# State-space scan layer beside a gated feed-forward with ternary-quantized weights

A Trainium2 kernel in raw Bass, and a series of changes to it. Each change is traced through the code, then its result is given.

The kernel adds to each token of four 512-token sequences the product of the output of a state-space scan branch and the output, passed through `ACT.Silu`, of a gated feed-forward branch. Every compute engine first follows the list `START`: it prepares the first sequence and quantizes the feed-forward weights as twelve 512-column chunks, which pass through four-slot bf16 buffers laid over `yacc`, `tf`, `src` and `res`. Then `sequence` runs for each of the four sequences, in four tiles of 128 tokens, the middle two sequences inside `Fori` loops. In each tile the tensor engine issues scan items and feed-forward matmuls, the vector engine and Pool prepare `src` rows and gather results, and ScalarE evaluates the activations. Semaphores with cumulative counts order the engines, and also order instructions of one engine where a later one needs an earlier one to be complete.

## The inputs

The reference program's inputs, by name, type and shape:

~~~text
L0_attn_hidden_states: float32 [4, 512, 256]
L0_attn_in_proj_w: float32 [1344, 256]
L0_attn_conv_w: float32 [768, 4]
L0_attn_conv_b: float32 [768]
L0_attn_dt_bias: float32 [64]
L0_attn_A_log: float32 [64]
L0_attn_D: float32 [64]
L0_attn_norm_w: float32 [512]
L0_attn_out_proj_w: float32 [256, 512]
L0_ffn_w_gate_up: float32 [2048, 256]
L0_ffn_w_proj: float32 [256, 1024]
~~~

## The kernel

This version passes the check below. Parts that the changes do not touch are left out, as marked.

~~~python
from contextlib import ExitStack
import numpy as np
import concourse.bass as bass
from concourse import mybir
F32 = mybir.dt.float32
F16 = mybir.dt.float16
BF16 = mybir.dt.bfloat16
ALU = mybir.AluOpType
ACT = mybir.ActivationFunctionType
P = 128
BATCH, SEQ, DM = 4, 512, 256
TPB = SEQ // P
TILES = BATCH * TPB
DIN, HEADS, STATE, TAPS = 512, 64, 128, 4
HD = DIN // HEADS
CONV = DIN + 2 * STATE
NCH = CONV // P
CB, CC = NCH - 2, NCH - 1
PROJ = DIN + CONV + HEADS
KT = DM // P
HID = 4 * DM
HALVES = HID // 512
HT = HID // P
GROUP = 64
EPS = 1e-5
EPS32 = float(np.finfo(np.float32).eps)
SIZES = [64, 32, 16, 8, 4, 2, 1]
LV = len(SIZES)
NSEG = LV + 1
SEG_END, SEG_START = LV - 1, LV
E_ALL, E_ONE = NSEG, NSEG + 1
ROUNDS = (NSEG + 2) // 2
DECAYS = range(2), range(2, 4), range(4, ROUNDS)
XS2 = 2.0 ** 11
HS2 = 2.0 ** 10
_e = np.linspace(0.0, 1.0, 20001)[1:]
_z = _e / (2.0 + _e)
LOG1P = [float(c) for c in np.polynomial.polynomial.Polynomial.fit(_z * _z, np.log1p(_e) / _z, 5).convert().coef]
NQ = KT * 2 * HALVES + HT // 2
QR = 4
ITEMS = [[("level", l) for l in range(LV)] + [("off", 0)] * (i > 0) + [("state", 0)] * (i < TPB - 1)
         for i in range(TPB)]
FLAT = [(i, kind, l) for i in range(TPB) for kind, l in ITEMS[i]]
POOL_PRE = {2, 4}
N_ITEMS = len(FLAT)
def is_pre(kind, l):
    return kind == "state" or (kind == "level" and l < LV - 1)
def on_pool(kind, l):
    return kind == "level" and l in POOL_PRE
FIRST_OF = [sum(len(x) for x in ITEMS[:i]) for i in range(TPB + 1)]
PRE_AT = [sum(is_pre(k, l) for _, k, l in FLAT[:n]) for n in range(N_ITEMS + 1)]
PREP_AT = [sum(is_pre(k, l) and on_pool(k, l) for _, k, l in FLAT[:n]) for n in range(N_ITEMS + 1)]
PREV_AT = [PRE_AT[n] - PREP_AT[n] for n in range(N_ITEMS + 1)]
POST_AT = [sum(k != "state" for _, k, _ in FLAT[:n]) for n in range(N_ITEMS + 1)]
ST_AT = [sum(k == "state" for _, k, _ in FLAT[:n]) for n in range(N_ITEMS + 1)]
ITEM_OF_PRE = [n for n in range(N_ITEMS) if is_pre(FLAT[n][1], FLAT[n][2])]
N_PREP, N_PREV, N_POST, N_ST = PREP_AT[-1], PREV_AT[-1], POST_AT[-1], ST_AT[-1]
XR, TR = 4, 5
TURN_H, DOWN = 1, 3
GATE_UP = 2
TURN_Y, MAMBA = [5, 4, 4, 4], [6, 5, 5, 5]
CB_NEXT = 5
SIDE, SHARES = 4, 5
FRONT = {(0, 0): [("turn_x", 0)], (0, 1): [("dt", 0)], (0, 2): [("gate", 0)], (0, 3): [("gate", 1), ("gate", 2)],
         (0, 4): [("gate", 3)],
         (1, 0): [("conv", 0)], (1, 1): [("conv", 1)], (1, 2): [("decays", 0)], (1, 3): [("decays", 1)],
         (1, 4): [("decays", 2)],
         (2, 0): [("conv", 2)], (2, 2): [("conv", 3)],
         (3, 0): [("conv", 4)], (3, 1): [("conv", 5)], (3, 2): [("back_x", 0), ("back_x", 1)], (3, 3): [("back_x", 2)],
         (3, 4): [("back_x", 3), ("back_b", 0)]}
def before(kind, i):
    return sum(part == kind for (tile, _), parts in FRONT.items() if tile < i for part, _ in parts)
START = [("turn_x", 0), ("dt", 0), ("gate", 0), ("gate", 1), ("weights", 0), ("gate", 2), ("gate", 3),
         ("weights", 1), ("conv", 0), ("weights", 2), ("conv", 1), ("weights", 3), ("conv", 2), ("weights", 4),
         ("conv", 3), ("weights", 5), ("conv", 4), ("weights", 6), ("conv", 5), ("weights", 7), ("back_x", 0),
         ("back_x", 1), ("weights", 8), ("back_x", 2), ("back_x", 3), ("weights", 9), ("back_b", 0), ("weights", 10),
         ("decays", 0), ("weights", 11), ("decays", 1), ("decays", 2)]
WF_IN = "wf_even_in", "wf_odd_in"
WEIGHTS_AHEAD = 3
assert [k for part, k in START if part == "weights"] == list(range(NQ))
DT_STEPS = 12
def user_before(n, ring, uses):
    if n >= ring:
        return 0, n - ring
    return 1, max(m for m in range(uses) if m % ring == n % ring)
def constants():
    k = np.arange(P)[:, None]
    r = np.arange(P)[None, :]
    seg, blk = [], []
    for s in SIZES[:-1]:
        even = (r // s) % 2 == 0
# ... lines 92 to 97 left out
N_CONST = P * (1 + NSEG + 1 + LV)
def build(nc, x_in, wi_in, wo_in, wf_in, cw_in, cb_in, dtb_in, alog_in, d_in, nw_in, const_in, out):
    with ExitStack() as ctx:
        def sb(name, shape, dt=F32):
            return ctx.enter_context(nc.sbuf_tensor(name, shape, dt))
        def sem(name):
            return ctx.enter_context(nc.semaphore(name))
        bank = [ctx.enter_context(nc.psum_tensor(f"bank{i}", [P, 512], F32)) for i in range(8)]
        GB, UB = bank[0], bank[1]
        SCAN = [bank[2], bank[3]]
        TB = [bank[4], bank[5]]
        MB, OB = bank[6], bank[7]
# ... lines 110 to 122 left out
        def segm(k):
            return cst[:, P * (1 + k):P * (2 + k)]
# ... lines 125 to 161 left out
        hgv = sb("hgv", [P, 1])
        hgr = sb("hgr", [P, 2])
        tf = sb("tf", [P, 2, 512])
        gjunk = sb("gjunk", [P, P])
        hh = sb("hh", [P, 2, HID])
        h, hn = hh[:, 0, :], hh[:, 1, :]
        hss = sb("hss", [P, 1])
        hv = sb("hv", [P, 1])
        hr = sb("hr", [P, 1])
        hhiT = sb("hhiT", [P, HID], F16)
        hloT = sb("hloT", [P, HID], F16)
        wstage = hh[:].rearrange("p a (b c) -> p (a b) c", c=512)
        wabs, wscale, wpos, wneg = (
            buf[:].rearrange("p a c -> p (a c)")[:, 0:QR * 256].bitcast(BF16).rearrange("p (b c) -> p b c", c=512)
            for buf in (yacc, tf, src, res))
        dden = dneg
        fout = sb("fout", [P, 2, DM])
        names = """x0_in xr_in wi_in wo_in wf_even_in wf_odd_in small_in ident_in const_in
            groups_set mhalf_set aexp aneg_set wo_scaled
            q_cast q_abs q_sum q_scale q_pos q_neg q_dir q_hat q_diff q_done
            ln_stats ln_step ln_vareps ln_rstd ln_xn
            xnT_ps xnT_sb xhi_sb xlo_sb
            dt_ps dt_raw dt_neg dt_exp dt_step
            gate_ps gate_silu
            conv_ps conv_a conv_b conv_c conv_d conv_out
            xnat_ps xnat_sb
            seg_ps seg_exp one_exp g_ps bnat_ps bnat_sb g_diag g_masked xdt_sb coef_sb y_init
            pre_v pre_p item_ps post y_add state_decay state_new
            gu_ps ffn_silu ffn_h h_sumsq h_var h_rstd h_norm
            hT_ps hhi_sb hlo_sb ffn_ps ffn_out
            hg_sb hg_sumsq hg_var hg_rstd hgT_ps hgT_sb mamba_ps mamba_out
            out_ready out_stored""".split()
        s = {n: sem(n) for n in names}
        def heads(ap):
            return ap.rearrange("p (h q) -> p h q", q=HD)
# ... lines 197 to 204 left out
        def spread(ap):
            return ap.unsqueeze(2).to_broadcast([P, HEADS, HD])
        def at_tile(buf, t):
            return buf[:, t, :] if isinstance(t, int) else buf[:, bass.ds(t, 1), :].rearrange("p o n -> p (o n)")
# ... lines 209 to 214 left out
        def _(sp):
            def bcast(v):
                return v.rearrange("(o n) -> o n", o=1).to_broadcast([P, HEADS])
            xr = x_in.rearrange("(t p) d -> p t d", p=P)
            sp.dma_start(xall[:, 0:TPB, :], xr[:, 0:TPB, :]).then_inc(s["x0_in"], 16)
            sp.dma_start(ident, const_in[:, 0:P]).then_inc(s["ident_in"], 16)
            sp.dma_start(wi[:], wi_in.rearrange("(k p) n -> p k n", p=P)).then_inc(s["wi_in"], 16)
            sp.dma_start(dtb[:], bcast(dtb_in)).then_inc(s["small_in"], 16)
            sp.dma_start(aneg[:], bcast(alog_in)).then_inc(s["small_in"], 16)
            sp.dma_start(convw[:], cw_in.rearrange("(c p) k -> p c k", p=P)).then_inc(s["small_in"], 16)
            sp.dma_start(convb[:], cb_in).then_inc(s["small_in"], 16)
            sp.dma_start(normw[:], nw_in).then_inc(s["small_in"], 16)
            sp.dma_start(dskip[:], bcast(d_in)).then_inc(s["small_in"], 16)
            for r in range(2):
                sp.dma_start(wstage[:, 2 * r:2 * r + 2, :], wf_in[:, 2 * r:2 * r + 2, :])\
                    .then_inc(s[WF_IN[r % 2]], 16)
            sp.dma_start(cst[:, P:N_CONST], const_in[:, P:N_CONST]).then_inc(s["const_in"], 16)
            for r in range(2, NQ // 2):
                j = 2 * r % QR
                sp.wait_ge(s["q_abs"], 2 * r + 2 - QR)
                sp.dma_start(wstage[:, j:j + 2, :], wf_in[:, 2 * r:2 * r + 2, :])\
                    .then_inc(s[WF_IN[r % 2]], 16)
            sp.dma_start(wo[:], wo_in.rearrange("(k p) n -> p k n", p=P)).then_inc(s["wo_in"], 16)
            sp.dma_start(xall[:, TPB:TILES, :], xr[:, TPB:TILES, :]).then_inc(s["xr_in"], 16)
            with sp.Fori(0, TILES) as t:
                sp.wait_ge(s["out_ready"], t + 1)
                sp.dma_start(out[bass.ds(t * P, P), :], at_tile(xall, t)).then_inc(s["out_stored"], 16)
            sp.wait_ge(s["out_stored"], 16 * TILES)
        @block.tensor
        def _(pe):
            mm = nc.tensor.matmul
            def front_a(bb):
                pe.wait_ge(s["ln_xn"], bb * TPB + TPB)
                for k in range(KT):
                    for i in range(TPB):
                        last = nc.tensor.transpose(TB[k][:, P * i:P * (i + 1)], xn[:, i, P * k:P * (k + 1)], ident)
                    last.then_inc(s["xnT_ps"], 1)
# ... lines 252 to 258 left out
            def front_gate(bb, i):
                if i >= 2:
                    pe.wait_ge(s["gate_silu"], bb * TPB + i - 1)
                for k in range(KT):
                    last = mm(bank[i % 2][:], xnT[:, k, P * i:P * (i + 1)], wi[:, k, 0:DIN],
                              start=k == 0, stop=k == KT - 1)
                last.then_inc(s["gate_ps"], 1)
            def channels(bb, c):
                if c >= 2:
                    pe.wait_ge(s["conv_d"], bb * NCH + c - 1)
                for k in range(KT):
                    last = mm(bank[c % 2][:], wi[:, k, DIN + P * c:DIN + P * (c + 1)], xnT[:, k, :],
                              start=k == 0, stop=k == KT - 1)
                last.then_inc(s["conv_ps"], 1)
            def back_x(bb, i):
                if i >= 2:
                    pe.wait_ge(s["xnat_sb"], bb * TPB + i - 1)
# ... lines 276 to 278 left out
            def back_b(bb):
                pe.wait_ge(s["xnat_sb"], bb * TPB + TPB - 1)
                for i in range(TPB):
                    last = nc.tensor.transpose(TB[0][:, P * i:P * (i + 1)], xcT[:, CB, P * i:P * (i + 1)], ident)
                last.then_inc(s["bnat_ps"], 1)
            def exponents(bb, rounds):
                da = da_all[:].rearrange("p i h -> p (i h)")
                for r in rounds:
                    if r >= 2:
                        pe.wait_ge(s["seg_exp"], bb * ROUNDS + r - 1)
                    for k in range(2 * r, min(2 * r + 2, NSEG + 1)):
                        n = TPB * HEADS * (k - 2 * r)
                        last = mm(TB[r % 2][:, n:n + TPB * HEADS], segm(k) if k < NSEG else ones, da,
                                  start=True, stop=True)
                    last.then_inc(s["seg_ps"], 1)
            def prepare(b, i):
                mm(OB[:, 0:P], xcT[:, CB, P * i:P * (i + 1)], xcT[:, CC, P * i:P * (i + 1)], start=True, stop=True)\
                    .then_inc(s["g_ps"], 1)
            def gate_up(b, i, q):
                if q == 1:
                    pe.wait_ge(s["ffn_h"], b * 2 * TPB + 2 * i + 1)
                for part, (dst, c0) in enumerate(((GB, 0), (UB, HALVES))):
                    n = 0
                    for half in (xhi, xlo):
                        for k in range(KT):
                            last = mm(dst[:], tokens(half, k, (b % 2) * SEQ + P * i, P), wq[:, 2 * HALVES * k + c0 + q, :],
                                      start=n == 0, stop=n == 2 * KT - 1)
                            n += 1
                last.then_inc(s["gu_ps"], 1)
# ... lines 308 to 383 left out
                    elif part == "back_x":
                        back_x(bb, k)
                    elif part == "back_b":
                        back_b(bb)
            def sequence(b, first, more):
                for i in range(TPB):
                    t = b * TPB + i
                    lo, hi = FIRST_OF[i], FIRST_OF[i + 1]
                    tail = i > 0 or not first
                    if i == 0:
                        pe.wait_ge(s["conv_d"], b * NCH + NCH)
                    elif i == 1 and more:
                        pe.wait_ge(s["gate_silu"], (b + 1) * TPB + before("gate", 1))
                    elif more:
                        pe.wait_ge(s["conv_d"], (b + 1) * NCH + before("conv", i))
                    else:
                        pe.wait_ge(s["ffn_h"], t * 2)
                    gate_up(b, i, 0)
                    for n in range(lo, hi):
                        scan_item(b, n, first)
                        if n == lo + TURN_H and tail:
                            if i == 0:
                                pe.wait_ge(s["bnat_sb"], b + 1)
                            elif i == 1 and more:
                                pe.wait_ge(s["xlo_sb"], (b + 2) * KT)
                            elif i == 2 and more:
                                pe.wait_ge(s["seg_exp"], (b + 2) * ROUNDS)
                            turn_h(t - 1)
                        if n == lo + DOWN and tail:
                            pe.wait_ge(s["g_masked"], t + 1)
                            ffn_down(t - 1)
                        if n == lo + GATE_UP:
                            gate_up(b, i, 1)
                        if n == lo + TURN_Y[i] and tail:
                            if i == 0 and more:
                                side(b + 1, 0, 1, first)
                                pe.wait_ge(s["xlo_sb"], (b + 2) * KT)
                            turn_y(t - 1)
                        if n == lo + MAMBA[i] and tail:
                            if i == 0 and more:
                                pe.wait_ge(s["dt_raw"], b + 2)
                            elif i > 1 or not first:
                                pe.wait_ge(s["mamba_out"], t - 1)
                            elif more:
                                pe.wait_ge(s["dt_raw"], 2)
                            mamba_down(t - 1)
                        if more and 0 <= n - lo - SIDE < SHARES - 1 and not (i == 0 and tail and n == lo + TURN_Y[0]):
                            side(b + 1, i, n - lo - SIDE, first)
                        if n == lo + CB_NEXT and i < TPB - 1:
                            if tail:
                                pe.wait_ge(s["ffn_out"], t)
                            else:
                                pe.wait_ge(s["g_masked"], 1)
                            prepare(b, i + 1)
                    if more:
                        side(b + 1, i, SHARES - 1, first)
                if more:
                    pe.wait_ge(s["ffn_out"], (b + 1) * TPB - 1)
                    pe.wait_ge(s["conv_out"], (b + 2) * NCH)
                    prepare(b + 1, 0)
            def weights(c):
                pe.wait_ge(s["q_abs"], c + 1)
                if c >= 2:
                    pe.wait_ge(s["q_scale"], c - 1)
                mm(SCAN[c % 2][:], groups[:], wabs[:, c % QR, :], start=True, stop=True).then_inc(s["q_sum"], 1)
            pe.wait_ge(s["ident_in"], 16)
            for part, k in START:
# ... lines 451 to 461 left out
                elif part == "conv":
                    if k == 0:
                        pe.wait_ge(s["gate_silu"], TPB)
                    channels(0, k)
                elif part == "back_x":
# ... lines 467 to 473 left out
                elif part == "decays":
# ... lines 475 to 478 left out
                    exponents(0, DECAYS[k])
            pe.wait_ge(s["conv_out"], NCH)
            prepare(0, 0)
            pe.wait_ge(s["q_done"], NQ)
            pe.wait_ge(s["wo_scaled"], DIN // P)
            sequence(0, True, True)
            with pe.Fori(1, BATCH - 1) as b:
# ... lines 486 to 494 left out
        def _(act):
            def run(out_ap, in_ap, func, name, **kw):
                nc.scalar.activation(out_ap, in_ap, func, **kw).then_inc(s[name], 1)
            def front_a(bb):
                for k in range(KT):
                    act.wait_ge(s["xnT_ps"], bb * KT + k + 1)
                    run(xnT[:, k, :], TB[k][:], ACT.Copy, "xnT_sb")
                for k in range(KT):
                    run(tokens(xhi, k, (bb % 2) * SEQ, SEQ), TB[k][:], ACT.Copy, "xhi_sb", scale=XS2)
# ... lines 504 to 521 left out
            def back_b(bb):
                act.wait_ge(s["bnat_ps"], bb + 1)
                run(bnat[:].rearrange("p i n -> p (i n)"), TB[0][:], ACT.Copy, "bnat_sb")
            def exponents(bb, rounds):
                for r in rounds:
                    n = min(2, NSEG + 1 - 2 * r)
                    act.wait_ge(s["seg_ps"], bb * ROUNDS + r + 1)
                    run(at_expo(bb, 2 * r, n), TB[r % 2][:, 0:n * TPB * HEADS].rearrange(
                        "p (k i h) -> p k i h", i=TPB, h=HEADS), ACT.Exp, "seg_exp")
                if r == ROUNDS - 1:
                    run(at_expo(bb, E_ONE, 1), da_all[:].unsqueeze(1), ACT.Exp, "one_exp")
            def half(b, i, q):
                t = b * TPB + i
                act.wait_ge(s["gu_ps"], t * 2 + q + 1)
                run(tf[:, q, :], GB[:], ACT.Silu, "ffn_silu", scale=1.0 / XS2)
            def norm_h(b, i):
                t = b * TPB + i
                act.wait_ge(s["ffn_h"], t * 2 + 2)
                run(hn, h, ACT.Square, "h_sumsq", accum_out=hss[:])
                act.wait_ge(s["h_sumsq"], t + 1)
                k = XS2 / HS2
                run(hv[:], hss[:], ACT.Copy, "h_var", scale=k * k / HID / XS2 ** 2, bias=EPS32 * k * k)
            def scale_h(b, i):
                t = b * TPB + i
                act.wait_ge(s["h_rstd"], t + 1)
                run(hn, h, ACT.Copy, "h_norm", scale=hr[:])
            def split_h(t):
                for g in range(2):
                    act.wait_ge(s["hT_ps"], t * 2 + g + 1)
                    run(hhiT[:, 512 * g:512 * (g + 1)], TB[g][:], ACT.Copy, "hhi_sb")
            def norm_y(t):
                act.wait_ge(s["hg_sb"], t + 1)
                run(hgT[:], hg[:], ACT.Square, "hg_sumsq", accum_out=hgss[:])
                act.wait_ge(s["hg_sumsq"], t + 1)
                run(hgv[:], hgss[:], ACT.Copy, "hg_var", scale=1.0 / DIN, bias=EPS)
            def ffn_out(t, i, behind):
                act.wait_ge(s["ffn_ps"], t + 1)
                if behind:
                    act.wait_ge(s["out_ready"], t - 1)
                run(fout[:, i % 2, :], OB[:, 0:DM], ACT.Silu, "ffn_out", scale=1.0 / HS2)
            def turn_y(t):
                act.wait_ge(s["hgT_ps"], t + 1)
                run(hgT[:], TB[0][:], ACT.Copy, "hgT_sb")
            def side(bb, i, j):
                for part, k in FRONT.get((i, j), []):
# ... lines 567 to 574 left out
                    elif part == "back_x":
                        if k == 0:
                            act.wait_ge(s["y_init"], bb * TPB)
                        back_x(bb, k)
                    elif part == "back_b":
# ... lines 580 to 582 left out
                    if part == "back_x" and k == 2:
                        act.wait_ge(s["item_ps"], bb * N_ITEMS)
                        conv_silu(bb, CC)
                for part, k in FRONT.get((i, j - 1), []):
                    if part == "conv" and k != CC:
                        conv_silu(bb, k)
            def sequence(b, first, more):
                for i in range(TPB):
                    t = b * TPB + i
                    tail = i > 0 or not first
                    half(b, i, 0)
                    if tail:
                        split_h(t - 1)
                    half(b, i, 1)
                    if tail:
                        ffn_out(t - 1, i - 1, i > 2 or not first)
                        norm_y(t - 1)
                    if i > 0:
                        turn_y(t - 1)
                    for j in range(SHARES):
                        if more:
                            side(b + 1, i, j)
                        if i == 0 and j == 0 and tail:
                            turn_y(t - 1)
                        if j == 1:
                            norm_h(b, i)
                        if j == 2:
                            scale_h(b, i)
            def weights(c):
                if c % 2 == 0:
                    act.wait_ge(s[WF_IN[c // 2 % 2]], c // 4 * 16 + 16)
                if c >= QR:
                    act.wait_ge(s["q_sum"], c - QR + 1)
                run(wq[:, c, :], wstage[:, c % QR, :], ACT.Copy, "q_cast")
                run(wabs[:, c % QR, :], wstage[:, c % QR, :], ACT.Abs, "q_abs")
            for part, k in START:
                if part == "turn_x":
                    front_a(0)
                elif part == "dt":
                    act.wait_ge(s["small_in"], 16 * 6)
                    run(aneg[:], aneg[:], ACT.Exp, "aexp")
                    front_dt(0)
                    for c in range(WEIGHTS_AHEAD):
                        weights(c)
                elif part == "gate":
                    front_gate(0, k)
                elif part == "weights" and k + WEIGHTS_AHEAD < NQ:
                    weights(k + WEIGHTS_AHEAD)
                elif part == "conv":
                    taps(0, k)
                    if k > 0:
                        conv_silu(0, k - 1)
                elif part == "back_x":
                    if k == 0:
                        conv_silu(0, CC)
                    back_x(0, k)
                elif part == "back_b":
                    back_b(0)
                elif part == "decays":
                    exponents(0, DECAYS[k])
            act.wait_ge(s["wo_in"], 16)
            for c in range(DIN // P):
                run(wo[:, c, :], wo[:, c, :], ACT.Copy, "wo_scaled", scale=normw[:, c:c + 1])
            sequence(0, True, True)
            with act.Fori(1, BATCH - 1) as b:
                sequence(b, False, True)
            sequence(BATCH - 1, False, False)
            split_h(TILES - 1)
            ffn_out(TILES - 1, TILES - 1, True)
            norm_y(TILES - 1)
            turn_y(TILES - 1)
        @block.gpsimd
        def _(pool):
            tt = nc.gpsimd.tensor_tensor
            def rsqrt(v, r, n_var, n_rstd, count):
                pool.wait_ge(s[n_var], count)
                tt(r, v, mhalf[:, 0:v.shape[1]], ALU.pow).then_inc(s[n_rstd], 1)
            def front_a(bb):
                rsqrt(vareps[:], rstd[:], "ln_vareps", "ln_rstd", bb + 1)
            def pre(b, n, first):
                i, kind, l = FLAT[n]
                m = PRE_AT[n]
                if l == min(POOL_PRE):
                    pool.wait_ge(s["xdt_sb"], b * TPB + i + 1)
                    pool.wait_ge(s["seg_exp"], (b + 1) * ROUNDS)
                back, before = user_before(m, XR, N_PREV + N_PREP)
                if back == 0 or not first:
                    pool.wait_ge(s["item_ps"], (b - back) * N_ITEMS + ITEM_OF_PRE[before] + 1)
                tt(heads(src[:, m % XR, :]), heads(xdt[:, i % 2, :]), decay((b % 2) * TPB + i, l),
                   ALU.mult).then_inc(s["pre_p"], 1)
            def start_y(b, i):
                t = b * TPB + i
                pool.wait_ge(s["coef_sb"], t + 1)
                pool.wait_ge(s["xnat_sb"], t + 1)
                tt(heads(yacc[:, i % 2, :]), heads(xnat[:, i, :]), spread(coef[:, i % 2, :]),
                   ALU.mult).then_inc(s["y_init"], 1)
            def gate_y(t, i, gates):
                tt(hg[:], yacc[:, i % 2, :], at_tile(sgate, gates), ALU.mult).then_inc(s["hg_sb"], 1)
            def norm_y(t, i):
                rsqrt(hgv[:], hgr[:, i % 2:i % 2 + 1], "hg_var", "hg_rstd", t + 1)
            def join(t, i):
                pool.wait_ge(s["mamba_out"], t + 1)
                tt(at_tile(xall, t), at_tile(xall, t), fout[:, i % 2, :], ALU.add).then_inc(s["out_ready"], 1)
            def sequence(b, first, more):
                for i in range(TPB):
                    t = b * TPB + i
                    lo, hi = FIRST_OF[i], FIRST_OF[i + 1]
                    tail = i > 0 or not first
                    pres = [n for n in range(lo, hi) if is_pre(*FLAT[n][1:]) and on_pool(*FLAT[n][1:])]
                    pre(b, pres.pop(0), first)
                    start_y(b, i)
                    for n in range(lo, hi):
                        kind = FLAT[n][1]
                        if pres and pres[0] <= n + 2:
                            pre(b, pres.pop(0), first)
                        if n == lo + 3 and 0 < i < TPB - 1:
                            pool.wait_ge(s["state_new"], b * N_ST + i)
                            tt(heads(sdec[:]), heads(state[:]), decay((b % 2) * TPB + i, E_ALL),
                               ALU.mult).then_inc(s["state_decay"], 1)
                        if kind != "state":
                            r = POST_AT[n]
                            pool.wait_ge(s["post"], b * N_POST + r + 1)
                            if n == lo:
                                pool.wait_ge(s["y_init"], t + 1)
                            else:
                                pool.wait_ge(s["y_add"], b * N_POST + r)
                            tt(yacc[:, i % 2, :], yacc[:, i % 2, :], res[:, r % TR, :], ALU.add)\
                                .then_inc(s["y_add"], 1)
                        if n == lo and tail:
                            gate_y(t - 1, i - 1, (b % 2) * TPB + i - 1 if i > 0 else ((b + 1) % 2) * TPB + TPB - 1)
                        if n == lo + TURN_Y[i] and tail:
                            norm_y(t - 1, i - 1)
                        if n == lo + 7 and tail:
                            join(t - 1, i - 1)
                        if n == lo + 1 and i == 0 and more:
                            front_a(b + 1)
                        if n == lo + SIDE + 1:
                            rsqrt(hv[:], hr[:], "h_var", "h_rstd", t + 1)
                    pool.wait_ge(s["y_add"], b * N_POST + POST_AT[hi])
            nc.gpsimd.memset(mhalf[:], -0.5).then_inc(s["mhalf_set"], 1)
            pool.wait_ge(s["mhalf_set"], 1)
            front_a(0)
            for part, k in START:
                if part == "weights":
                    j = k % QR
                    pool.wait_ge(s["q_neg"], k + 1)
                    tt(wpos[:, j, :], wpos[:, j, :], wneg[:, j, :], ALU.subtract).then_inc(s["q_dir"], 1)
                    pool.wait_ge(s["q_dir"], k + 1)
                    tt(wpos[:, j, :], wpos[:, j, :], wscale[:, j, :], ALU.mult).then_inc(s["q_hat"], 1)
            pool.wait_ge(s["xr_in"], 16)
            sequence(0, True, True)
            with pool.Fori(1, BATCH - 1) as b:
                sequence(b, False, True)
            sequence(BATCH - 1, False, False)
            gate_y(TILES - 1, TILES - 1, (BATCH - 1) % 2 * TPB + TPB - 1)
            norm_y(TILES - 1, TILES - 1)
            join(TILES - 1, TILES - 1)
        @block.vector
        def _(dve):
            v = nc.vector
            stt = v.scalar_tensor_tensor
            def front_stats(bb):
                for i in range(TPB):
                    v.bn_stats(stats[:, i, :], at_tile(xall, bb * TPB + i)).then_inc(s["ln_stats"], 1)
            def front_var(bb):
# ... lines 748 to 759 left out
                chain(stt(spread_, gap, DM / 4.0, spread_, ALU.mult, ALU.add))
                v.tensor_scalar(vareps[:], spread_, 1.0 / DM, EPS, ALU.mult, ALU.add).then_inc(s["ln_vareps"], 1)
            def front_xn(bb):
                dve.wait_ge(s["ln_rstd"], bb + 1)
                for i in range(TPB):
                    v.tensor_scalar(xn[:, i, :], at_tile(xall, bb * TPB + i), meanvar[:, i, 0:1], rstd[:, i:i + 1],
                                    ALU.subtract, ALU.mult).then_inc(s["ln_xn"], 1)
            def front_xlo(bb):
                for k in range(KT):
                    dve.wait_ge(s["xhi_sb"], bb * KT + k + 1)
                    stt(tokens(xlo, k, (bb % 2) * SEQ, SEQ), TB[k][:], XS2, tokens(xhi, k, (bb % 2) * SEQ, SEQ),
                        ALU.mult, ALU.subtract).then_inc(s["xlo_sb"], 1)
            def front_dt(bb):
                dve.wait_ge(s["dt_ps"], bb + 1)
                v.tensor_tensor(dtraw[:], MB[:, 0:TPB * HEADS].rearrange("p (i h) -> p i h", h=HEADS),
                                dtb[:].unsqueeze(1).to_broadcast([P, TPB, HEADS]), ALU.add).then_inc(s["dt_raw"], 1)
                dve.wait_ge(s["dt_raw"], bb + 1)
                stt(dneg[:], dtraw[:], -1.0, dtraw[:], ALU.mult, ALU.min).then_inc(s["dt_neg"], 1)
            def dt_steps(bb, k0, k1):
                dt = at_tiles(dt_all, (bb % 2) * TPB, TPB)
# ... lines 780 to 800 left out
            def conv_taps(bb, c):
                dve.wait_ge(s["conv_a"], bb * NCH + c + 1)
                for tap, name in ((2, "conv_b"), (1, "conv_c"), (0, "conv_d")):
                    sh = TAPS - 1 - tap
                    stt(ca[:, c % 2, sh:SEQ], bank[c % 2][:, 0:SEQ - sh], convw[:, c, tap:tap + 1],
                        ca[:, c % 2, sh:SEQ], ALU.mult, ALU.add).then_inc(s[name], 1)
                    if tap > 0:
                        dve.wait_ge(s[name], bb * NCH + c + 1)
            def prepare(b, i):
                t = b * TPB + i
                dve.wait_ge(s["xnat_sb"], t + 1)
                v.tensor_tensor(heads(xdt[:, i % 2, :]), heads(xnat[:, i, :]), spread(at_tile(dt_all, (b % 2) * TPB + i)),
                                ALU.mult).then_inc(s["xdt_sb"], 1)
                dve.wait_ge(s["g_ps"], t + 1)
                stt(gjunk[:], OB[:, 0:P], 1.0, ident, ALU.mult, ALU.mult,
                    accum_out=gdiag[:, i % 2:i % 2 + 1]).then_inc(s["g_diag"], 1)
                v.tensor_tensor(gmask[:, i % 2, :, :], OB[:, 0:P].unsqueeze(1).to_broadcast([P, LV, P]), blkm,
                                ALU.mult).then_inc(s["g_masked"], 1)
                dve.wait_ge(s["g_diag"], t + 1)
                stt(coef[:, i % 2, :], at_tile(dt_all, (b % 2) * TPB + i), gdiag[:, i % 2:i % 2 + 1], dskip[:],
                    ALU.mult, ALU.add).then_inc(s["coef_sb"], 1)
            def pre(b, n, first):
                i, kind, l = FLAT[n]
# ... lines 824 to 826 left out
                if back == 0 or not first:
                    dve.wait_ge(s["item_ps"], (b - back) * N_ITEMS + ITEM_OF_PRE[before] + 1)
                v.tensor_tensor(heads(src[:, m % XR, :]), heads(xdt[:, i % 2, :]), decay((b % 2) * TPB + i, e),
                                ALU.mult).then_inc(s["pre_v"], 1)
# ... lines 831 to 834 left out
            def split_h(t):
                for g in range(2):
                    dve.wait_ge(s["hhi_sb"], t * 2 + g + 1)
                    v.tensor_tensor(hloT[:, 512 * g:512 * (g + 1)], TB[g][:], hhiT[:, 512 * g:512 * (g + 1)],
                                    ALU.subtract).then_inc(s["hlo_sb"], 1)
            def mamba_out(t, i):
                dve.wait_ge(s["hg_rstd"], t + 1)
# ... lines 842 to 853 left out
            def sequence(b, first, more):
                for i in range(TPB):
                    t = b * TPB + i
                    lo, hi = FIRST_OF[i], FIRST_OF[i + 1]
                    tail = i > 0 or not first
                    pres = [n for n in range(lo, hi) if is_pre(*FLAT[n][1:]) and not on_pool(*FLAT[n][1:])]
                    dve.wait_ge(s["xdt_sb"], t + 1)
                    if i == 0:
                        dve.wait_ge(s["seg_exp"], (b + 1) * ROUNDS)
                        dve.wait_ge(s["one_exp"], b + 1)
                    while pres and pres[0] <= lo + 2:
                        pre(b, pres.pop(0), first)
                    if more and i == 0:
                        front_stats(b + 1)
                    for n in range(lo, hi):
                        kind, l = FLAT[n][1:]
                        if pres and pres[0] <= n + 2:
                            pre(b, pres.pop(0), first)
                        dve.wait_ge(s["item_ps"], b * N_ITEMS + n + 1)
                        if kind == "state" and i == 0:
                            v.tensor_copy(state[:], SCAN[n % 2][:]).then_inc(s["state_new"], 1)
                        elif kind == "state":
                            dve.wait_ge(s["state_decay"], b * (N_ST - 1) + i)
                            v.tensor_tensor(state[:], SCAN[n % 2][:], sdec[:], ALU.add).then_inc(s["state_new"], 1)
                        else:
                            e = SEG_START if kind == "off" else (E_ONE if l == LV - 1 else l)
                            r = POST_AT[n]
                            back, before = user_before(r, TR, N_POST)
                            if back == 0 or not first:
                                dve.wait_ge(s["y_add"], (b - back) * N_POST + before + 1)
                            v.tensor_tensor(heads(res[:, r % TR, :]), heads(SCAN[n % 2][:]),
                                            decay((b % 2) * TPB + i, e), ALU.mult).then_inc(s["post"], 1)
                        if n == lo:
                            if tail:
                                dve.wait_ge(s["h_norm"], t)
                            half(b, i, 0)
                        if n == lo + TURN_H + 1 and tail:
                            split_h(t - 1)
                        if n == lo and i == 0 and more:
                            front_var(b + 1)
                        if n == lo + GATE_UP + 1:
                            half(b, i, 1)
                        if n == lo + GATE_UP and i == 0 and more:
                            front_xn(b + 1)
                        if n == lo + MAMBA[i] + 1 and tail:
                            mamba_out(t - 1, i - 1)
                        if n == lo + CB_NEXT + 1 and i < TPB - 1:
                            prepare(b, i + 1)
                        if more and 0 <= n - lo - SIDE < SHARES - 1:
                            side(b + 1, i, n - lo - SIDE)
                        if more and i == 1 and n < lo + 5:
                            dt_steps(b + 1, 2 + 2 * (n - lo), 4 + 2 * (n - lo))
                    if more:
                        side(b + 1, i, SHARES - 1)
                    if more and i == 0:
                        dt_steps(b + 1, 0, 2)
                if more:
                    prepare(b + 1, 0)
            above = 0.5 * (1.0 + 2.0 ** -8)
            def weight_signs(c):
                j = c % QR
                dve.wait_ge(s["q_sum"], c + 1)
                if c >= QR:
                    dve.wait_ge(s["q_done"], c - QR + 1)
                v.tensor_scalar(wscale[:, j, :], SCAN[c % 2][:], 1.0 / GROUP, 1e-8, ALU.mult, ALU.max)\
                    .then_inc(s["q_scale"], 1)
                dve.wait_ge(s["q_scale"], c + 1)
                stt(wpos[:, j, :], wscale[:, j, :], above, wq[:, c, :], ALU.mult, ALU.is_lt).then_inc(s["q_pos"], 1)
                stt(wneg[:, j, :], wscale[:, j, :], -above, wq[:, c, :], ALU.mult, ALU.is_gt).then_inc(s["q_neg"], 1)
            def weight_values(c):
                j = c % QR
                dve.wait_ge(s["q_hat"], c + 1)
                v.tensor_tensor(wpos[:, j, :], wpos[:, j, :], wq[:, c, :], ALU.subtract).then_inc(s["q_diff"], 1)
                dve.wait_ge(s["q_diff"], c + 1)
                v.tensor_tensor(wq[:, c, :], wq[:, c, :], wpos[:, j, :], ALU.add).then_inc(s["q_done"], 1)
            v.memset(groups[:], 0.0).then_inc(s["groups_set"], 1)
            dve.wait_ge(s["groups_set"], 1)
            for g in range(P // GROUP):
                at = slice(GROUP * g, GROUP * (g + 1))
                v.memset(groups[at, at], 1.0).then_inc(s["groups_set"], 1)
            dve.wait_ge(s["x0_in"], 16)
            for part, k in START:
                if part == "turn_x":
                    front_stats(0)
                    front_var(0)
                    front_xn(0)
                    front_xlo(0)
                elif part == "dt":
                    dve.wait_ge(s["small_in"], 16 * 6)
                    front_dt(0)
                    dve.wait_ge(s["aexp"], 1)
                    v.tensor_scalar(aneg[:], aneg[:], -1.0, None, ALU.mult).then_inc(s["aneg_set"], 1)
                elif part == "gate" and k == 1:
                    dve.wait_ge(s["aneg_set"], 1)
                    dt_steps(0, 0, DT_STEPS)
                elif part == "weights":
                    weight_signs(k)
                    if k >= 2:
                        weight_values(k - 2)
                elif part == "conv":
                    conv_taps(0, k)
            dve.wait_ge(s["const_in"], 16)
            dve.wait_ge(s["xr_in"], 16)
            prepare(0, 0)
            weight_values(NQ - 2)
            weight_values(NQ - 1)
            dve.wait_ge(s["q_done"], NQ)
            sequence(0, True, True)
            with dve.Fori(1, BATCH - 1) as b:
                sequence(b, False, True)
            sequence(BATCH - 1, False, False)
            split_h(TILES - 1)
            mamba_out(TILES - 1, TILES - 1)
def kernel(**inputs):
    import concourse.bacc as _bacc
    from concourse.bass_utils import run_bass_kernel_spmd as _run
    a = {k: np.asarray(v) for k, v in inputs.items()}
    gu = a["L0_ffn_w_gate_up"].T.reshape(KT, P, 2 * HALVES, 512)
    dn = a["L0_ffn_w_proj"].T.reshape(HT // 2, 2, P, DM)
# ... lines 973 to 988 left out
    for name, v in arrays.items():
        v = np.ascontiguousarray(v)
        maps[f"in_{name}"] = v
        aps.append(nc.dram_tensor(f"in_{name}", v.shape, mybir.dt.from_np(v.dtype), kind="ExternalInput").ap())
    o = nc.dram_tensor("out_0", (BATCH * SEQ, DM), F32, kind="ExternalOutput").ap()
# ... lines 994 to 997 left out
~~~

## The check

Each version is built for the chip and then run in the instruction-level simulator with its race detector on. The run must end, and the outputs must be finite and agree with the reference within bounds. A version can fail by a data race (a PSUM bank conflict among them), a semaphore race, a deadlock, NaN or inf, wrong values, a read of memory that it has not written, or a refusal by the build. The simulator fills memory that was never written with NaN and refuses most reads of bytes that still belong to an earlier tile.

## Change 1, to the kernel above

~~~diff
--- before.py
+++ after.py
@@ -76,6 +76,7 @@
          ("back_x", 1), ("weights", 8), ("back_x", 2), ("back_x", 3), ("weights", 9), ("back_b", 0), ("weights", 10),
          ("decays", 0), ("weights", 11), ("decays", 1), ("decays", 2)]
 WF_IN = "wf_even_in", "wf_odd_in"
+POOL_DIFF = 6
 WEIGHTS_AHEAD = 3
 assert [k for part, k in START if part == "weights"] == list(range(NQ))
 DT_STEPS = 12
@@ -729,6 +730,9 @@
                     tt(wpos[:, j, :], wpos[:, j, :], wneg[:, j, :], ALU.subtract).then_inc(s["q_dir"], 1)
                     pool.wait_ge(s["q_dir"], k + 1)
                     tt(wpos[:, j, :], wpos[:, j, :], wscale[:, j, :], ALU.mult).then_inc(s["q_hat"], 1)
+                    if k < POOL_DIFF:
+                        pool.wait_ge(s["q_hat"], k + 1)
+                        tt(wpos[:, j, :], wpos[:, j, :], wq[:, k, :], ALU.subtract).then_inc(s["q_diff"], 1)
             pool.wait_ge(s["xr_in"], 16)
             sequence(0, True, True)
             with pool.Fori(1, BATCH - 1) as b:
@@ -922,8 +926,9 @@
                 stt(wneg[:, j, :], wscale[:, j, :], -above, wq[:, c, :], ALU.mult, ALU.is_gt).then_inc(s["q_neg"], 1)
             def weight_values(c):
                 j = c % QR
-                dve.wait_ge(s["q_hat"], c + 1)
-                v.tensor_tensor(wpos[:, j, :], wpos[:, j, :], wq[:, c, :], ALU.subtract).then_inc(s["q_diff"], 1)
+                if c >= POOL_DIFF:
+                    dve.wait_ge(s["q_hat"], c + 1)
+                    v.tensor_tensor(wpos[:, j, :], wpos[:, j, :], wq[:, c, :], ALU.subtract).then_inc(s["q_diff"], 1)
                 dve.wait_ge(s["q_diff"], c + 1)
                 v.tensor_tensor(wq[:, c, :], wq[:, c, :], wpos[:, j, :], ALU.add).then_inc(s["q_done"], 1)
             v.memset(groups[:], 0.0).then_inc(s["groups_set"], 1)
~~~

The change moves the `q_diff` subtraction for the first six weight chunks from the vector engine to Pool, and leaves the later chunks on the vector engine. Two things are to be checked: whether `q_diff` counts chunks in order although two engines increment it, and whether Pool's reads of `wq` and its in-place write of `wpos` are ordered against `weight_values` and the slot's refill by `weight_signs`.

Pool does the `q_diff` subtraction only under `if k < POOL_DIFF:`, so it raises `q_diff` for chunks 0 to 5. `weight_values(5)` waits for `q_diff` ≥ 6, and the vector engine's first `q_diff` subtraction stands behind it in `weight_values(6)`. All six Pool counts are in before the vector engine adds the seventh, so each value names its chunk.

Before chunk k, Pool waits for `q_neg` ≥ k + 1. `weight_signs(k)` raises that after `q_sum`, which the tensor engine raises after `q_abs` ≥ k + 1. The Trainium skill's PSUM page gives ScalarE a strict FIFO queue, and `q_cast` precedes `q_abs`, so `wq[:, k, :]` is written. `pool.wait_ge(s["q_hat"], k + 1)` completes the product before the in-place subtraction.

The vector addition, which reads `wpos` and rewrites `wq`, waits for `q_diff` ≥ k + 1, so Pool has finished with both. `weight_signs(c)` refills slot c % 4 only at `q_done` ≥ c - 3, the addition of chunk c - 4. That addition is issued at weights step c - 2, two steps before the refill, so the wait can be met.

Verdict: it passes the check.

Result: the version passed the check.

## Change 2, on top of change 1

~~~diff
--- before.py
+++ after.py
@@ -76,7 +76,7 @@
          ("back_x", 1), ("weights", 8), ("back_x", 2), ("back_x", 3), ("weights", 9), ("back_b", 0), ("weights", 10),
          ("decays", 0), ("weights", 11), ("decays", 1), ("decays", 2)]
 WF_IN = "wf_even_in", "wf_odd_in"
-POOL_DIFF = 6
+POOL_DIFF = 4
 WEIGHTS_AHEAD = 3
 assert [k for part, k in START if part == "weights"] == list(range(NQ))
 DT_STEPS = 12
@@ -172,14 +172,14 @@
         hhiT = sb("hhiT", [P, HID], F16)
         hloT = sb("hloT", [P, HID], F16)
         wstage = hh[:].rearrange("p a (b c) -> p (a b) c", c=512)
-        wabs, wscale, wpos, wneg = (
+        wabs, wscale, wbig, wsign = (
             buf[:].rearrange("p a c -> p (a c)")[:, 0:QR * 256].bitcast(BF16).rearrange("p (b c) -> p b c", c=512)
             for buf in (yacc, tf, src, res))
         dden = dneg
         fout = sb("fout", [P, 2, DM])
         names = """x0_in xr_in wi_in wo_in wf_even_in wf_odd_in small_in ident_in const_in
             groups_set mhalf_set aexp aneg_set wo_scaled
-            q_cast q_abs q_sum q_scale q_pos q_neg q_dir q_hat q_diff q_done
+            q_cast q_abs q_sign q_sum q_scale q_big q_size q_hat q_diff q_done
             ln_stats ln_step ln_vareps ln_rstd ln_xn
             xnT_ps xnT_sb xhi_sb xlo_sb
             dt_ps dt_raw dt_neg dt_exp dt_step
@@ -232,7 +232,7 @@
             sp.dma_start(cst[:, P:N_CONST], const_in[:, P:N_CONST]).then_inc(s["const_in"], 16)
             for r in range(2, NQ // 2):
                 j = 2 * r % QR
-                sp.wait_ge(s["q_abs"], 2 * r + 2 - QR)
+                sp.wait_ge(s["q_sign"], 2 * r + 2 - QR)
                 sp.dma_start(wstage[:, j:j + 2, :], wf_in[:, 2 * r:2 * r + 2, :])\
                     .then_inc(s[WF_IN[r % 2]], 16)
             sp.dma_start(wo[:], wo_in.rearrange("(k p) n -> p k n", p=P)).then_inc(s["wo_in"], 16)
@@ -613,9 +613,11 @@
                 if c % 2 == 0:
                     act.wait_ge(s[WF_IN[c // 2 % 2]], c // 4 * 16 + 16)
                 if c >= QR:
-                    act.wait_ge(s["q_sum"], c - QR + 1)
+                    act.wait_ge(s["q_big"], c - QR + 1)
+                    act.wait_ge(s["q_hat"], c - QR + 1)
                 run(wq[:, c, :], wstage[:, c % QR, :], ACT.Copy, "q_cast")
                 run(wabs[:, c % QR, :], wstage[:, c % QR, :], ACT.Abs, "q_abs")
+                run(wsign[:, c % QR, :], wstage[:, c % QR, :], ACT.Sign, "q_sign")
             for part, k in START:
                 if part == "turn_x":
                     front_a(0)
@@ -726,13 +728,14 @@
             for part, k in START:
                 if part == "weights":
                     j = k % QR
-                    pool.wait_ge(s["q_neg"], k + 1)
-                    tt(wpos[:, j, :], wpos[:, j, :], wneg[:, j, :], ALU.subtract).then_inc(s["q_dir"], 1)
-                    pool.wait_ge(s["q_dir"], k + 1)
-                    tt(wpos[:, j, :], wpos[:, j, :], wscale[:, j, :], ALU.mult).then_inc(s["q_hat"], 1)
+                    pool.wait_ge(s["q_big"], k + 1)
+                    tt(wbig[:, j, :], wbig[:, j, :], wscale[:, j, :], ALU.mult).then_inc(s["q_size"], 1)
+                    pool.wait_ge(s["q_size"], k + 1)
+                    pool.wait_ge(s["q_sign"], k + 1)
+                    tt(wbig[:, j, :], wbig[:, j, :], wsign[:, j, :], ALU.mult).then_inc(s["q_hat"], 1)
                     if k < POOL_DIFF:
                         pool.wait_ge(s["q_hat"], k + 1)
-                        tt(wpos[:, j, :], wpos[:, j, :], wq[:, k, :], ALU.subtract).then_inc(s["q_diff"], 1)
+                        tt(wbig[:, j, :], wbig[:, j, :], wq[:, k, :], ALU.subtract).then_inc(s["q_diff"], 1)
             pool.wait_ge(s["xr_in"], 16)
             sequence(0, True, True)
             with pool.Fori(1, BATCH - 1) as b:
@@ -922,15 +925,14 @@
                 v.tensor_scalar(wscale[:, j, :], SCAN[c % 2][:], 1.0 / GROUP, 1e-8, ALU.mult, ALU.max)\
                     .then_inc(s["q_scale"], 1)
                 dve.wait_ge(s["q_scale"], c + 1)
-                stt(wpos[:, j, :], wscale[:, j, :], above, wq[:, c, :], ALU.mult, ALU.is_lt).then_inc(s["q_pos"], 1)
-                stt(wneg[:, j, :], wscale[:, j, :], -above, wq[:, c, :], ALU.mult, ALU.is_gt).then_inc(s["q_neg"], 1)
+                stt(wbig[:, j, :], wscale[:, j, :], above, wabs[:, j, :], ALU.mult, ALU.is_lt).then_inc(s["q_big"], 1)
             def weight_values(c):
                 j = c % QR
                 if c >= POOL_DIFF:
                     dve.wait_ge(s["q_hat"], c + 1)
-                    v.tensor_tensor(wpos[:, j, :], wpos[:, j, :], wq[:, c, :], ALU.subtract).then_inc(s["q_diff"], 1)
+                    v.tensor_tensor(wbig[:, j, :], wbig[:, j, :], wq[:, c, :], ALU.subtract).then_inc(s["q_diff"], 1)
                 dve.wait_ge(s["q_diff"], c + 1)
-                v.tensor_tensor(wq[:, c, :], wq[:, c, :], wpos[:, j, :], ALU.add).then_inc(s["q_done"], 1)
+                v.tensor_tensor(wq[:, c, :], wq[:, c, :], wbig[:, j, :], ALU.add).then_inc(s["q_done"], 1)
             v.memset(groups[:], 0.0).then_inc(s["groups_set"], 1)
             dve.wait_ge(s["groups_set"], 1)
             for g in range(P // GROUP):
~~~

The change forms each quantized weight from a magnitude test on `wabs` and an `ACT.Sign` result in `wsign`, replacing `wpos` and `wneg`, and sets `POOL_DIFF` to 4. Two things are to be checked: whether `q_big` and `q_hat` order every refill of `wabs` and `wsign` after its readers without a cycle of waits, and whether `wbig` takes the signed values that `wpos` held.

ScalarE's `weights(c)` refills slot c % 4 of `wabs` and `wsign`. `wabs` has two readers, the tensor engine's group sum and the vector comparison behind `dve.wait_ge(s["q_sum"], c + 1)`, so `q_big` ≥ c - 3 proves both for chunk c - 4. `wsign` is read by Pool's second product, which `q_hat` ≥ c - 3 proves. At weights step k, ScalarE issues `weights(k + 3)` and waits for chunk k - 1. That chunk's comparison and products belong to step k - 1, and its `q_abs` and `q_sign` were issued earlier still. Each wait points back along `START`, so no circle closes. SP reloads `wstage` on `q_sign`, the last of its three reads.

`wbig` becomes 1 where `wscale` times `above` is below `wabs`, else 0. Pool multiplies by `wscale` and, after `q_sign` ≥ k + 1, by the sign. `wscale` is at least 1e-8, so a zero weight fails the comparison. The values are minus scale, zero and scale, the same three as `wpos` held. `weight_values(3)` waits for `q_diff` ≥ 4 before the vector engine's first `q_diff` subtraction.

Verdict: it passes the check.

Result: the version passed the check.

## Change 3, on top of change 1

~~~diff
--- before.py
+++ after.py
@@ -76,7 +76,7 @@
          ("back_x", 1), ("weights", 8), ("back_x", 2), ("back_x", 3), ("weights", 9), ("back_b", 0), ("weights", 10),
          ("decays", 0), ("weights", 11), ("decays", 1), ("decays", 2)]
 WF_IN = "wf_even_in", "wf_odd_in"
-POOL_DIFF = 6
+POOL_DIFF = 8
 WEIGHTS_AHEAD = 3
 assert [k for part, k in START if part == "weights"] == list(range(NQ))
 DT_STEPS = 12
@@ -962,7 +962,6 @@
             prepare(0, 0)
             weight_values(NQ - 2)
             weight_values(NQ - 1)
-            dve.wait_ge(s["q_done"], NQ)
             sequence(0, True, True)
             with dve.Fori(1, BATCH - 1) as b:
                 sequence(b, False, True)
~~~

The change has Pool do the `q_diff` subtraction for eight chunks and removes the vector engine's `q_done` wait before `sequence`. Two things are to be checked: whether `q_diff` counts chunks in order where the work passes from Pool to the vector engine, and whether every first-sequence write to `src`, which shares memory with `wpos`, follows the last `weight_values` read there.

Pool raises `q_diff` for chunks 0 to 7. `weight_values(7)` waits for `q_diff` ≥ 8, and the vector engine's first `q_diff` subtraction follows in `weight_values(8)`, so the counts stay in order.

`wpos` covers the first 1024 words of `src` in slots of 256 words; slots 2 and 3 lie in the 512-word row `src[:, 1, :]`. Chunk 11 uses slot 3. The vector engine issues `prepare(0, 0)`, `weight_values(10)`, `weight_values(11)`, then `sequence`. There `xdt_sb` ≥ 1 was raised by `prepare(0, 0)`, ahead of both chunks, and `seg_exp` ≥ 5 and `one_exp` ≥ 1 come from ScalarE's `decays` parts. Before the last addition, `q_diff` ≥ 12 proves only the subtraction.

The `while` loop then prepares levels 0 and 1. Level 1 has m = 1; `user_before` returns back = 1 and `first` is true, so `item_ps` is not waited for. It writes row 1 with chunk 11's addition, a reader of that row, never shown complete. VectorE's queue is strict FIFO and the level 0 preparation stands between the two, so the broken rule is the check's demand for a completion wait.

Verdict: it fails with a data race.

Result: the version failed with a data race.

~~~text
RaceCondition: Single-core race (core 0)
WRITE(src) without proper synchronization with prior op READ(src) which is DVE instruction #109, but this WRITE is only synchronized with DVE instructions through #108.
Prior Instruction I-3453 : DVE TensorTensor wait:S[q_diff]>=12 out=[dt.bfloat16@wq_set+5632:[[6144, 128], [1, 512]]] in=[dt.bfloat16@wq_set+5632:[[6144, 128], [1, 512]], dt.bfloat16@src_set+1536:[[4096, 128], [1, 512]]] op=AluOpType.add  update:S[q_done]++1
Current Instruction I-3458 : DVE TensorTensor out=[dt.float32@src_set+512:[[2048, 128], [1, 512]]] in=[dt.float32@xdt_set:[[1024, 128], [1, 512]], dt.float32@expo_set+64:[[5120, 128], [1, 64], [0, 8]]] op=AluOpType.mult  update:S[pre_v]++1
~~~

## Change 4, on top of change 2

~~~diff
--- before.py
+++ after.py
@@ -76,7 +76,7 @@
          ("back_x", 1), ("weights", 8), ("back_x", 2), ("back_x", 3), ("weights", 9), ("back_b", 0), ("weights", 10),
          ("decays", 0), ("weights", 11), ("decays", 1), ("decays", 2)]
 WF_IN = "wf_even_in", "wf_odd_in"
-POOL_DIFF = 4
+POOL_DIFF = 0
 WEIGHTS_AHEAD = 3
 assert [k for part, k in START if part == "weights"] == list(range(NQ))
 DT_STEPS = 12
~~~

The change sets `POOL_DIFF` to 0, so the vector engine does the `q_diff` subtraction for every chunk and Pool stops at `q_hat`. Two things are to be checked: whether each vector subtraction in `weight_values` sees the finished `wbig` slot that `q_hat` announces, and whether the waits on `q_hat`, `q_diff` and `q_done` can all be met in the order the engines issue their work.

With `POOL_DIFF` at 0, `if k < POOL_DIFF:` is never true and `if c >= POOL_DIFF:` always is. The vector subtraction of chunk c follows `dve.wait_ge(s["q_hat"], c + 1)`. Pool raises `q_hat` once per chunk, on its second in-place product, after `q_size` ≥ k + 1 and `q_sign` ≥ k + 1. Each Q7 core works in FIFO order, and an instruction completes when all eight are done, so count c + 1 means a finished slot. The slot's refill, `weight_signs(c + 4)`, waits for `q_done` ≥ c + 1.

At weights step k the vector engine issues `weight_signs(k)`, then `weight_values(k - 2)`. The first needs `q_done` ≥ k - 3, whose addition was issued at step k - 2. The second needs `q_hat` ≥ k - 1, for which Pool needs `q_big` ≥ k - 1 from `weight_signs(k - 2)`. ScalarE's refill at step k waits for chunk k - 1. The vector engine raises `q_diff` itself just before waiting for it. `weight_values(10)` and `weight_values(11)` bring `q_done` to 12, where the vector and tensor engines wait.

Verdict: it passes the check.

Result: the version passed the check.

## Change 5, on top of change 1

~~~diff
--- before.py
+++ after.py
@@ -76,7 +76,7 @@
          ("back_x", 1), ("weights", 8), ("back_x", 2), ("back_x", 3), ("weights", 9), ("back_b", 0), ("weights", 10),
          ("decays", 0), ("weights", 11), ("decays", 1), ("decays", 2)]
 WF_IN = "wf_even_in", "wf_odd_in"
-POOL_DIFF = 6
+POOL_DIFF = 8
 WEIGHTS_AHEAD = 3
 assert [k for part, k in START if part == "weights"] == list(range(NQ))
 DT_STEPS = 12
~~~

The change raises `POOL_DIFF` from 6 to 8, so Pool also does the `q_diff` subtraction for chunks 6 and 7. Two things are to be checked: whether the vector engine increments `q_diff` for chunk 8 only after Pool's eight increments, and whether `weight_signs` refills a `wpos` slot only after Pool's subtraction and the vector addition have finished with it.

`if k < POOL_DIFF:` now holds for chunks 0 to 7, and `if c >= POOL_DIFF:` for chunks 8 to 11. The vector engine passes `weight_values(7)`, with its wait for `q_diff` ≥ 8, before it reaches the subtraction in `weight_values(8)`. Only Pool can supply those eight counts, so the vector engine's first increment is the ninth and belongs to chunk 8.

Chunks 6 and 7 use slots 2 and 3, whose next occupants are chunks 10 and 11. Pool waits for `q_hat` ≥ k + 1, reads `wq[:, k, :]`, rewrites `wpos` in place and raises `q_diff`. The vector addition of chunk 6 waits for `q_diff` ≥ 7 and raises `q_done` to 7. `weight_signs(10)` waits for exactly that count before it writes slot 2. Chunk 7 gives `q_diff` 8 and `q_done` 8, for which `weight_signs(11)` waits. The two additions are issued at weights steps 8 and 9, ahead of the refills at steps 10 and 11, so the waits can be met. `dve.wait_ge(s["q_done"], NQ)` still closes the last slots before `sequence`.

Verdict: it passes the check.

Result: the version passed the check.

## Change 6, on top of change 1

~~~diff
--- before.py
+++ after.py
@@ -41,7 +41,7 @@
 ITEMS = [[("level", l) for l in range(LV)] + [("off", 0)] * (i > 0) + [("state", 0)] * (i < TPB - 1)
          for i in range(TPB)]
 FLAT = [(i, kind, l) for i in range(TPB) for kind, l in ITEMS[i]]
-POOL_PRE = {2, 4}
+POOL_PRE = {1, 4}
 N_ITEMS = len(FLAT)
 def is_pre(kind, l):
     return kind == "state" or (kind == "level" and l < LV - 1)
~~~

The change sets `POOL_PRE` to levels 1 and 4, so Pool prepares `src` for level 1 and the vector engine for level 2. Two things are to be checked: whether Pool's first `src` write for level 1 follows the last `weight_values` reads of the `wpos` chunks sharing that memory, and whether the `pre_p` and `pre_v` counts still name the right preparation for every scan item.

Level 1 of tile 0 has m = 1, so Pool's first preparation writes `src[:, 1, :]`. `wpos` has four 256-word slots at the start of `src`, and slots 2 and 3, last holding chunks 10 and 11, fill that 512-word row. Pool's last write there is chunk 11's product by `wscale`, which raises `q_hat` to 12. Pool's earlier wait, `q_dir` ≥ 12, proves Pool's work only through the instruction before it.

Pool then waits for `xr_in`, `xdt_sb` ≥ 1 and `seg_exp` ≥ 5. `xdt_sb` comes from `prepare(0, 0)`, behind `weight_values(9)`, whose wait on `q_hat` reached only 10. The other two come from a load and from ScalarE's exponents. `user_before` gives back = 1 with `first` true, so `item_ps` is skipped. The row is rewritten with the product not shown complete.

A second fault is that `weight_values(10)` and `weight_values(11)` follow `prepare(0, 0)` and may still have to read the row. The first needs nothing from them, and the vector engine must still pass `g_ps` and `g_diag`, so it can be met before any of their reads. The preparation counts `PREP_AT` and `PREV_AT` are computed from `on_pool`, as each engine's list of preparations is, so they still agree.

Verdict: it fails with a data race.

Result: the version failed with a data race.

~~~text
RaceCondition: Single-core race (core 0)
WRITE(src) without proper synchronization with prior op WRITE(src) which is Pool instruction #37, but this WRITE is only synchronized with Pool instructions through #36.
Prior Instruction I-2490 :  PL TensorTensor wait:S[q_dir]>=12 out=[dt.bfloat16@src_set+1536:[[4096, 128], [1, 512]]] in=[dt.bfloat16@src_set+1536:[[4096, 128], [1, 512]], dt.bfloat16@tf_set+1536:[[2048, 128], [1, 512]]] op=AluOpType.mult  update:S[q_hat]++1
Current Instruction I-2494 :  PL TensorTensor wait:S[seg_exp]>=5 out=[dt.float32@src_set+512:[[2048, 128], [1, 512]]] in=[dt.float32@xdt_set:[[1024, 128], [1, 512]], dt.float32@expo_set+64:[[5120, 128], [1, 64], [0, 8]]] op=AluOpType.mult  update:S[pre_p]++1
~~~
